# A change to a kernel

A Trainium2 kernel in raw Bass. Each change is traced through the code before it is run; then its result is given, and at the end why.

## The inputs

From the reference program:

~~~python
kernel_name = 'mk_flamingo_gated_d1_seqx_r4_1e1a6c'
~~~

The reference program's inputs, by name, type and shape:

~~~text
x: float32 [8, 256, 512]
ctx_2048: float32 [8, 256, 512]
g_xattn: float32 [1]
g_ffn: float32 [1]
L0_xattn_theta_w: float32 [128, 256]
L0_xattn_theta_b: float32 [128]
L0_xattn_phi_w: float32 [128, 256]
L0_xattn_phi_b: float32 [128]
L0_xattn_g_w: float32 [128, 256]
L0_xattn_g_b: float32 [128]
L0_xattn_ln_gamma: float32 [128, 512]
L0_xattn_ln_beta: float32 [128, 512]
L0_xattn_out_w: float32 [256, 128]
L0_xattn_out_b: float32 [256]
L0_ffn_w1: float32 [2048, 512]
L0_ffn_w2: float32 [2048, 512]
L0_ffn_w3: float32 [512, 2048]
~~~

## The kernel

This version passes the check below.

~~~python
from contextlib import ExitStack
import concourse.bass as bass
from concourse import mybir
F32 = mybir.dt.float32
BF16 = mybir.dt.bfloat16
F32R = mybir.dt.float32r
ALU = mybir.AluOpType
ACT = mybir.ActivationFunctionType
AX_X = mybir.AxisListType.X
P = 128
ROUND = 1.5 * 2.0 ** 23
LN_EPS = 1e-5
RMS_EPS = 1e-6
QUANT_EPS = 1e-5
QMAX = 127.0
class Tally:
    def __init__(self, sem):
        self.sem, self.n = sem, 0
    def inc(self, ins):
        ins.then_inc(self.sem, 1)
        self.n += 1
    def wait(self, eng):
        eng.wait_ge(self.sem, self.n)
def gated_cross_attention_bitffn(nc, x, ctx_in, gates_in, biases_in, theta_wt, phi_wt, g_wt, gamma, beta, out_wt, w1t, w2t, w3t,
                                 out):
    B, D, T = x.shape
    L = theta_wt.shape[1]
    FF = w1t.shape[1]
    DH = D // P
    TC = T // P
    NT = B * DH
    NU = NT // 2
    KI = T // P
    KF = FF // P
    FC = FF // 512
    WCOLS = KI * FF
    WCH = WCOLS // 4
    WP = WCOLS // 8
    HF = FF // 2
    assert L == P and D == 2 * P and T == 512 and B == 8 and FC == 4 and KF * T == WCOLS
    x_v = x.rearrange("b (h p) t -> b p h t", p=P)
    c_v = ctx_in.rearrange("b (h p) t -> b p h t", p=P)
    out_v = out.rearrange("b (h p) t -> p (b h) t", p=P)
    w_views = [w1t.rearrange("(k p) f -> p k f", p=P), w2t.rearrange("(k p) f -> p k f", p=P),
               w3t.rearrange("(k p) o -> p k o", p=P)]
    with ExitStack() as ctx:
        def sb(name, shape, dt=F32):
            return ctx.enter_context(nc.sbuf_tensor(name, shape, dt))
        def ps(name, shape, dt=F32):
            return ctx.enter_context(nc.psum_tensor(name, shape, dt))
        def sem(name):
            return ctx.enter_context(nc.semaphore(name))
        stage = sb("stage", [P, 2 * WCOLS])
        wq = sb("wq", [P, 3 * WCOLS], BF16)
        x2 = sb("x2", [P, NT * T])
        c_sb = sb("c_sb", [P, 2, DH, T])
        xn = sb("xn", [P, DH, T])
        th = sb("th", [P, 2, T], F32R)
        ph = sb("ph", [P, 2, T], F32R)
        gs = sb("gs", [P, 2, T])
        prob = sb("prob", [P, 2, TC, T])
        probT = sb("probT", [P, 2, T])
        hn = sb("hn", [P, T])
        theta_w = sb("theta_w", [P, DH, L])
        phi_w = sb("phi_w", [P, DH, L])
        g_w = sb("g_w", [P, DH, L])
        out_w = sb("out_w", [P, D])
        gam = sb("gam", [P, T])
        bet = sb("bet", [P, T])
        biases = sb("biases", [P, 3 + DH])
        gates = sb("gates", [P, 2])
        tg = sb("tg", [P, 2])
        ident = sb("ident", [P, P])
        identb = sb("identb", [P, P], BF16)
        avg = sb("avg", [P, P])
        neground = sb("neground", [P, 1])
        neghalf = sb("neghalf", [P, 2])
        xst = sb("xst", [P, DH, 6])
        xmv = sb("xmv", [P, DH, 2])
        xve = sb("xve", [P, DH])
        xrs = sb("xrs", [P, DH])
        nmax = sb("nmax", [P, TC])
        esum = sb("esum", [P, TC])
        rsum = sb("rsum", [P, TC])
        tst = sb("tst", [P, 6])
        tmv = sb("tmv", [P, 2])
        tsc = sb("tsc", [P, 8])
        wsum = sb("wsum", [P, 3, 8])
        wpart = sb("wpart", [P, 1])
        wmt = sb("wmt", [P, 1])
        winv = sb("winv", [P, 1])
        fk = sb("fk", [P, 3])
        y_odd = sb("y_odd", [P, 2, T])
        fst_u = sb("fst", [P, 2, 2, 6])
        fmv_u = sb("fmv", [P, 2, 2, 2])
        fsc_u = sb("fsc", [P, 2, 12, 2])
        s12 = sb("s12", [P, 2, 2, 2])
        m2 = sb("m2", [P, 2])
        ssq = sb("ssq", [P, 2])
        hsc = sb("hsc", [P, 8])
        dq = sb("dq", [P, 4])
        S1 = WCOLS
        y_sb = [stage[:, S1:S1 + WP].rearrange("p (k t) -> p k t", k=2), y_odd]
        xq = stage[:, S1 + WP:S1 + WP + T].bitcast(BF16)
        xT = [stage[:, S1 + WP + (1 + k) * T:S1 + WP + (2 + k) * T].bitcast(BF16) for k in range(2)]
        sil = [stage[:, S1 + WP + (3 + k) * T:S1 + WP + (4 + k) * T] for k in range(3)]
        h_sb = [stage[:, S1 + (4 + 2 * k) * WP:S1 + (6 + 2 * k) * WP] for k in range(2)]
        hq = [prob[:, k, 0:2].rearrange("p a t -> p (a t)").bitcast(BF16) for k in range(2)]
        hT = [prob[:, k, 2:4].rearrange("p a t -> p (a t)").bitcast(BF16) for k in range(2)]
        xo = [stage[:, 4 * WP + k * T:4 * WP + (k + 1) * T] for k in range(2)]
        junk = xn[:, :, :].rearrange("p h t -> p (h t)")
        banks = [ps(f"bank{n}", [P, 512]) for n in range(8)]
        b_th, b_ph, b_g, b_tx, b_at, b_st = banks[0], banks[1], banks[2], banks[3], banks[6], banks[7]
        b_pt = [banks[4], banks[5]]
        def b_sc(i, c):
            return banks[(4, 5, 6, 2)[c] if i == 0 else (0, 1, 0, 2)[c]]
        b_dn = [banks[3], banks[7]]
        pair0, pair1, pair2 = (banks[0], banks[1]), (banks[2], banks[6]), (banks[4], banks[5])
        def up_banks(n):
            if n < 8:
                return (pair0, pair1, pair0, pair2, pair0, pair2, pair0, pair2)[n]
            return (pair1, pair0, pair2)[(n - 8) % 3]
        (consts_loaded, theta_w_loaded, phi_w_loaded, g_w_loaded, small_loaded, ident_made, gates_ready, xvar_ready, xrstd_ready, xn_ready, cb_made,
         xc_made, proj_done, th_ready, ph_ready, g_ready, thl_ready, phl_ready, sc_done, smax_ready, exp_done, rsum_ready,
         pnorm_ready, pT_done, pT_ready, tx_done, lmean_ready, mu_done, dev_ready, var_done, txvar_ready, txrstd_ready,
         gam_done, hn_ready, z_ready, out_done, x2_ready, wabs_done, wpart_ready, wtot_done, winv_ready, wround_done,
         wq_done) = [sem(n) for n in (
            "consts_loaded", "theta_w_loaded", "phi_w_loaded", "g_w_loaded", "small_loaded", "ident_made", "gates_ready", "xvar_ready",
            "xrstd_ready", "xn_ready", "cb_made", "xc_made", "proj_done", "th_ready", "ph_ready", "g_ready", "thl_ready",
            "phl_ready", "sc_done", "smax_ready", "exp_done", "rsum_ready", "pnorm_ready", "pT_done", "pT_ready", "tx_done",
            "lmean_ready", "mu_done", "dev_ready", "var_done", "txvar_ready", "txrstd_ready", "gam_done", "hn_ready",
            "z_ready", "out_done", "x2_ready", "wabs_done", "wpart_ready", "wtot_done", "winv_ready", "wround_done",
            "wq_done")]
        x_loaded = [sem(f"x_loaded{b}") for b in range(B)]
        c_loaded = [sem(f"c_loaded{s}") for s in range(2)]
        w_loaded = [[sem(f"w_loaded{k}{c}") for c in range(4)] for k in range(2)]
        (fvar_ready, y_ready, fr_ready, fqs_ready, xq_ready, s12_ready, up1_done, up2_done,
         sil_done, hm_done, sq_done, hms_ready, hr_ready, qs_ready, hq_ready, dn_done, xo_ready, tail_a_ready, tail_q_ready,
         tail_t_done, tail_T_ready) = [sem(n) for n in (
            "fvar_ready", "y_ready", "fr_ready", "fqs_ready", "xq_ready", "s12_ready",
            "up1_done", "up2_done", "sil_done", "hm_done", "sq_done", "hms_ready", "hr_ready", "qs_ready", "hq_ready",
            "dn_done", "xo_ready", "tail_a_ready", "tail_q_ready", "tail_t_done", "tail_T_ready")]
        tail_q1_ready, tail_T1_ready = sem("tail_q1_ready"), sem("tail_T1_ready")
        xT_loaded = [sem(f"xT_loaded{k}") for k in range(2)]
        hT_loaded = [[sem(f"hT_loaded{k}{h}") for h in range(2)] for k in range(2)]
        xo_free = [sem(f"xo_free{k}") for k in range(2)]
        dve_chain, pool_chain = sem("dve_chain"), sem("pool_chain")
        NSMALL, NCONST = 2, 3
        block = ctx.enter_context(nc.Block())
        def piece(k, p):
            at = (k % 2) * WCOLS + p * WP
            return stage[:, at:at + WP]
        @block.sync
        def _(sp):
            def load_x(b):
                sp.dma_start(x2[:, 2 * b * T:2 * (b + 1) * T].rearrange("p (h t) -> p h t", h=DH), x_v[b])\
                    .then_inc(x_loaded[b], 16)
            def load_c(b):
                if b >= 2:
                    sp.wait_ge(xc_made, 2 * (b - 1))
                sp.dma_start(c_sb[:, b % 2], c_v[b]).then_inc(c_loaded[b % 2], 16)
            def load_weight(k, c):
                n = w_views[k].shape[1] // 4
                if k == 2:
                    sp.wait_ge(wq_done, 2 * c + 2)
                dst = stage[:, (k % 2) * WCOLS + c * WCH:(k % 2) * WCOLS + (c + 1) * WCH]
                sp.dma_start(dst.rearrange("p (k f) -> p k f", k=n), w_views[k][:, n * c:n * (c + 1), :])\
                    .then_inc(w_loaded[k % 2][c], 16)
            load_x(0)
            load_c(0)
            load_x(1)
            load_c(1)
            for c in range(4):
                load_weight(0, c)
            for dst, src in ((gam[:, :], gamma), (bet[:, :], beta), (out_w[:, :], out_wt)):
                sp.dma_start(dst, src).then_inc(consts_loaded, 16)
            load_x(2)
            load_weight(1, 0)
            load_weight(1, 1)
            load_c(2)
            load_weight(1, 2)
            load_weight(1, 3)
            load_x(3)
            load_c(3)
            load_x(4)
            load_x(5)
            load_c(4)
            load_x(6)
            load_x(7)
            load_weight(2, 0)
            load_c(5)
            load_weight(2, 1)
            load_weight(2, 2)
            load_c(6)
            load_weight(2, 3)
            load_c(7)
            def turn_x(u):
                sp.wait_ge(xq_ready, u + 1)
                if u >= 2:
                    sp.wait_ge(up2_done, 8 * (u - 1))
                sp.dma_start_transpose(xT[u % 2].rearrange("p (n r) -> p n r", r=P), xq).then_inc(xT_loaded[u % 2], 16)
            def turn_h(t):
                for half in range(2):
                    sp.wait_ge(hq_ready, 2 * t + half + 1)
                    if t >= 2 and half == 0:
                        sp.wait_ge(dn_done, t - 1)
                    lo, hi = half * HF, (half + 1) * HF
                    sp.dma_start_transpose(hT[t % 2][:, lo:hi].rearrange("p (n r) -> p n r", r=P), hq[t % 2][:, lo:hi])\
                        .then_inc(hT_loaded[t % 2][half], 16)
            def store(t):
                sp.wait_ge(xo_ready, t + 1)
                sp.dma_start(out_v[:, t:t + 1, :], xo[t % 2].rearrange("p (k t) -> p k t", k=1))\
                    .then_inc(xo_free[t % 2], 16)
            turn_x(0)
            turn_x(1)
            for t in range(1, NT):
                turn_h(t - 1)
                if t % 2 == 0 and t // 2 + 1 < NU:
                    turn_x(t // 2 + 1)
                if t >= 3:
                    store(t - 3)
            for t in range(NT - 3, NT):
                store(t)
            for k in range(2):
                sp.wait_ge(xo_free[k], 16 * NU)
        @block.gpsimd
        def _(pool):
            G = nc.gpsimd
            link = Tally(pool_chain)
            G.memset(ident[:, :], 0.0).then_inc(ident_made, 1)
            G.memset(identb[:, :], 0.0).then_inc(ident_made, 1)
            G.memset(avg[:, :], 1.0 / P).then_inc(ident_made, 1)
            G.memset(neghalf[:, :], -0.5).then_inc(ident_made, 1)
            G.memset(neground[:, :], -ROUND).then_inc(ident_made, 1)
            pool.wait_ge(ident_made, 5)
            for m in (ident, identb):
                G.affine_select(out=m[:, :], in_=m[:, :], compare_op=ALU.not_equal, fill=1.0, base=0,
                                pattern=[[-1, P]], channel_multiplier=1).then_inc(ident_made, 1)
            def power(dst, src):
                return G.tensor_tensor(dst, src, neghalf[:, 0:src.shape[1]], ALU.pow)
            def x_root(i):
                pool.wait_ge(xvar_ready, 2 * i + 2)
                if i >= 1:
                    pool.wait_ge(xn_ready, 2 * i)
                link.inc(G.tensor_scalar(xve[:, :], xmv[:, :, 1], LN_EPS, 1.0, ALU.add, ALU.mult))
                link.wait(pool)
                power(xrs[:, :], xve[:, :]).then_inc(xrstd_ready, 1)
            def tx_root(i):
                pool.wait_ge(txvar_ready, i + 1)
                power(tsc[:, 5:6], tsc[:, 4:5]).then_inc(txrstd_ready, 1)
            def normalise(i):
                pool.wait_ge(rsum_ready, i + 1)
                for c in range(TC):
                    G.tensor_scalar(prob[:, i % 2, c], prob[:, i % 2, c], rsum[:, c:c + 1], 1.0, ALU.mult, ALU.mult)\
                        .then_inc(pnorm_ready, 1)
            def gated_context(i):
                if i < 2:
                    pool.wait_ge(gates_ready, 1)
                pool.wait_ge(proj_done, 3 * i + 1)
                for o in range(DH):
                    at = c_sb[:, i % 2, o]
                    G.tensor_scalar(at, at, biases[:, 3 + o:4 + o], tg[:, 0:1], ALU.add, ALU.mult).then_inc(cb_made, 1)
            def weight_round(k, p):
                if p == 0:
                    pool.wait_ge(winv_ready, k + 1)
                G.tensor_scalar(piece(k, p), piece(k, p), winv[:, 0:1], ROUND, ALU.mult, ALU.add).then_inc(wround_done, 1)
            def rounds(k, lo, hi):
                for p in range(lo, hi):
                    weight_round(k, p)
            def prep_root(u):
                fmv, fsc = fmv_u[:, u % 2], fsc_u[:, u % 2]
                pool.wait_ge(fvar_ready, 2 * u + 2)
                link.inc(G.tensor_scalar(fsc[:, 0], fmv[:, :, 1], LN_EPS, 1.0, ALU.add, ALU.mult))
                link.wait(pool)
                link.inc(power(fsc[:, 1], fsc[:, 0]))
                link.wait(pool)
                link.inc(G.tensor_tensor(fsc[:, 4], fmv[:, :, 1], fsc[:, 1], ALU.mult))
                link.wait(pool)
                link.inc(G.tensor_tensor(fsc[:, 5], fsc[:, 4], fsc[:, 1], ALU.mult))
                link.wait(pool)
                link.inc(G.tensor_scalar(fsc[:, 2], fsc[:, 5], RMS_EPS, 1.0, ALU.add, ALU.mult))
                link.wait(pool)
                link.inc(power(fsc[:, 3], fsc[:, 2]))
                link.wait(pool)
                G.tensor_tensor(fsc[:, 7], fsc[:, 1], fsc[:, 3], ALU.mult).then_inc(fr_ready, 1)
            def prep_quant(u):
                y, fsc = y_sb[u % 2], fsc_u[:, u % 2]
                pool.wait_ge(fqs_ready, u + 1)
                for k in range(2):
                    link.inc(G.tensor_scalar(y[:, k], y[:, k], fsc[:, 11, k:k + 1], ROUND, ALU.mult, ALU.add))
                if u >= 1:
                    pool.wait_ge(xT_loaded[(u - 1) % 2], 16 * ((u - 1) // 2 + 1))
                link.wait(pool)
                G.tensor_scalar(xq, y[:, :, :].rearrange("p k t -> p (k t)"), -ROUND, 1.0, ALU.add, ALU.mult)\
                    .then_inc(xq_ready, 1)
            def root_h(t):
                pool.wait_ge(sq_done, 2 * t + 2)
                link.inc(G.tensor_tensor(hsc[:, 1:2], ssq[:, 0:1], ssq[:, 1:2], ALU.add))
                link.wait(pool)
                hms = G.tensor_scalar(hsc[:, 2:3], hsc[:, 1:2], 1.0 / FF, RMS_EPS, ALU.mult, ALU.add)
                hms.then_inc(hms_ready, 1)
                pool.wait_ge(hms_ready, t + 1)
                if t >= 1:
                    pool.wait_ge(qs_ready, t)
                power(hsc[:, 3:4], hsc[:, 2:3]).then_inc(hr_ready, 1)
            def quant_h(t):
                if t < 2:
                    pool.wait_ge(pT_done, 4 * (B - 1 + t))
                pool.wait_ge(qs_ready, t + 1)
                h = h_sb[t % 2]
                for half in range(2):
                    part = h[:, half * HF:(half + 1) * HF]
                    link.inc(G.tensor_scalar(part, part, hsc[:, 5:6], ROUND, ALU.mult, ALU.add))
                for half in range(2):
                    lo, hi = half * HF, (half + 1) * HF
                    if t >= 2:
                        pool.wait_ge(hT_loaded[t % 2][half], 16 * (t // 2))
                    pool.wait_ge(pool_chain, link.n - 1 + half)
                    G.tensor_scalar(hq[t % 2][:, lo:hi], h[:, lo:hi], -ROUND, 1.0, ALU.add, ALU.mult).then_inc(hq_ready, 1)
            x_root(0)
            gated_context(0)
            x_root(1)
            for i in range(1, B):
                normalise(i - 1)
                gated_context(i)
                if i + 1 < B:
                    x_root(i + 1)
                if i >= 2:
                    tx_root(i - 2)
                if i >= 6:
                    prep_root(i - 6)
                if i == 2:
                    rounds(0, 0, 4)
                elif i == 3:
                    rounds(0, 4, 8)
                elif i == 4:
                    rounds(1, 0, 4)
                elif i == 5:
                    rounds(1, 4, 8)
                elif i == 7:
                    prep_quant(0)
                    rounds(2, 0, 3)
                    prep_quant(1)
            normalise(B - 1)
            tx_root(B - 2)
            rounds(2, 3, 8)
            root_h(0)
            tx_root(B - 1)
            quant_h(0)
            for t in range(2, NT):
                u = t // 2 + 1
                root_h(t - 1)
                if t == 2:
                    prep_root(2)
                quant_h(t - 1)
                if t % 2 == 0 and u < NU:
                    prep_quant(u)
                if t % 2 == 1 and u + 1 < NU:
                    prep_root(u + 1)
            root_h(NT - 1)
        @block.scalar
        def _(act):
            A = nc.scalar
            def load_projection(dst, src, loaded):
                act.dma_start(dst[:, :, :], src.rearrange("(h p) l -> p h l", p=P)).then_inc(loaded, 16)
            load_projection(theta_w, theta_wt, theta_w_loaded)
            act.dma_start(biases[:, :], biases_in).then_inc(small_loaded, 16)
            act.dma_start(gates[:, :], gates_in.rearrange("(a n) -> a n", a=1).to_broadcast([P, 2]))\
                .then_inc(small_loaded, 16)
            load_projection(phi_w, phi_wt, phi_w_loaded)
            load_projection(g_w, g_wt, g_w_loaded)
            act.wait_ge(small_loaded, 16 * NSMALL)
            A.activation(tg[:, :], gates[:, :], ACT.Tanh).then_inc(gates_ready, 1)
            def weight_abs(k, p):
                if p % 2 == 0:
                    act.wait_ge(w_loaded[k % 2][p // 2], 16 * (k // 2 + 1))
                at = k * WCOLS + p * WP
                A.activation(wq[:, at:at + WP], piece(k, p), ACT.Abs, accum_out=wsum[:, k, p:p + 1]).then_inc(wabs_done, 1)
            def weight_sign(k, p):
                act.wait_ge(wround_done, 8 * k + p + 1)
                at = k * WCOLS + p * WP
                A.activation(wq[:, at:at + WP], piece(k, p), ACT.Sign, bias=neground[:, 0:1]).then_inc(wq_done, 1)
            M, S = weight_abs, weight_sign
            weight_work = {
                0: (None, None, None, None, (M, 0, 0), (M, 0, 1), None),
                1: ((M, 0, 2), (M, 0, 3), (M, 0, 4), None, (M, 0, 5), (M, 0, 6), (M, 0, 7)),
                2: ((M, 1, 0), (M, 1, 1), (M, 1, 2), (M, 1, 3), (M, 1, 4), (M, 1, 5), (M, 1, 6)),
                3: ((M, 1, 7), None, (S, 0, 0), (S, 0, 1), (S, 0, 2), None, (S, 0, 3)),
                4: ((S, 0, 4), (S, 0, 5), (S, 0, 6), (S, 0, 7), (M, 2, 0), (M, 2, 1), (M, 2, 2)),
                5: ((S, 1, 0), (S, 1, 1), (S, 1, 2), (S, 1, 3), (M, 2, 3), (M, 2, 4), (M, 2, 5)),
                6: ((S, 1, 4), (S, 1, 5), (S, 1, 6), (S, 1, 7), (M, 2, 6), (M, 2, 7), None),
                7: (None,) * 7,
            }
            def slot(i, n):
                if weight_work[i][n] is not None:
                    step, k, p = weight_work[i][n]
                    step(k, p)
            def theta_high(i):
                act.wait_ge(proj_done, 3 * i + 1)
                A.activation(th[:, 0], b_th[:, :], ACT.Identity, bias=biases[:, 0:1]).then_inc(th_ready, 1)
            def phi_high(i):
                act.wait_ge(proj_done, 3 * i + 2)
                A.activation(ph[:, 0], b_ph[:, :], ACT.Identity, bias=biases[:, 1:2]).then_inc(ph_ready, 1)
            def g_copy(i):
                act.wait_ge(proj_done, 3 * i + 3)
                A.copy(gs[:, i % 2], b_g[:, :]).then_inc(g_ready, 1)
            def relu(i):
                act.wait_ge(hn_ready, i + 1)
                A.activation(hn[:, :], hn[:, :], ACT.Relu).then_inc(z_ready, 1)
            def p_copy(i, c):
                act.wait_ge(pT_done, 4 * i + c + 1)
                A.copy(probT[:, c % 2], b_pt[c % 2][:, :]).then_inc(pT_ready, 1)
            def exp(i, c):
                act.wait_ge(smax_ready, 4 * i + c + 1)
                A.activation(prob[:, i % 2, c], b_sc(i, c)[:, :], ACT.Exp, bias=nmax[:, c:c + 1],
                             accum_out=esum[:, c:c + 1]).then_inc(exp_done, 1)
            def center(u):
                act.wait_ge(fvar_ready, 2 * u + 2)
                if u >= 2:
                    act.wait_ge(xq_ready, u - 1)
                for k in range(2):
                    A.activation(y_sb[u % 2][:, k], x2[:, (2 * u + k) * T:(2 * u + k + 1) * T], ACT.Identity, scale=-1.0,
                                 bias=fmv_u[:, u % 2, k, 0:1]).then_inc(y_ready, 1)
            def silu(t, c):
                n, u, k = 4 * t + c, t // 2, t % 2
                if c == 0 and k == 0:
                    act.wait_ge(s12_ready, 2 * u + 2)
                if n >= 3:
                    act.wait_ge(hm_done, n - 2)
                act.wait_ge(up1_done, n + 1)
                A.activation(sil[n % 3], up_banks(n)[0][:, :], ACT.Silu, scale=s12[:, u % 2, 0, k:k + 1]).then_inc(sil_done, 1)
            def square(t, half):
                act.wait_ge(hm_done, 4 * t + 2 * half + 2)
                if half == 0 and t >= 1:
                    act.wait_ge(hms_ready, t)
                A.activation(junk, h_sb[t % 2][:, half * HF:(half + 1) * HF], ACT.Square,
                             accum_out=ssq[:, half:half + 1]).then_inc(sq_done, 1)
            for i in range(B):
                slot(i, 0)
                slot(i, 1)
                theta_high(i)
                slot(i, 2)
                phi_high(i)
                slot(i, 3)
                g_copy(i)
                if i >= 1:
                    p_copy(i - 1, 0)
                    p_copy(i - 1, 1)
                exp(i, 0)
                if i >= 2:
                    relu(i - 2)
                slot(i, 4)
                exp(i, 1)
                if i >= 1:
                    p_copy(i - 1, 2)
                slot(i, 5)
                if i == B - 1:
                    center(1)
                exp(i, 2)
                if i >= 1:
                    p_copy(i - 1, 3)
                slot(i, 6)
                if i == B - 2:
                    center(0)
                exp(i, 3)
            silu(0, 0)
            weight_sign(2, 0)
            silu(0, 1)
            p_copy(B - 1, 0)
            p_copy(B - 1, 1)
            relu(B - 2)
            p_copy(B - 1, 2)
            square(0, 0)
            p_copy(B - 1, 3)
            weight_sign(2, 1)
            weight_sign(2, 2)
            silu(0, 2)
            weight_sign(2, 3)
            silu(0, 3)
            weight_sign(2, 4)
            square(0, 1)
            silu(1, 0)
            weight_sign(2, 5)
            silu(1, 1)
            relu(B - 1)
            square(1, 0)
            weight_sign(2, 6)
            silu(1, 2)
            weight_sign(2, 7)
            silu(1, 3)
            square(1, 1)
            center(2)
            for t in range(2, NT):
                u = t // 2 + 2
                silu(t, 0)
                silu(t, 1)
                square(t, 0)
                silu(t, 2)
                silu(t, 3)
                square(t, 1)
                if t % 2 == 1 and u < NU:
                    center(u)
            act.wait_ge(tail_a_ready, 1)
            for half in range(1):
                act.wait_ge(hT_loaded[1][half], 16 * (NU - 1))
            A.activation(hq[1][:, 0:HF], h_sb[1][:, 0:HF], ACT.Identity, bias=neground[:, 0:1]).then_inc(tail_q_ready, 1)
            act.wait_ge(tail_t_done, 1)
            A.copy(hT[1][:, 0:HF], banks[0][:, :].bitcast(BF16)).then_inc(tail_T_ready, 1)
        @block.vector
        def _(dve):
            V = nc.vector
            link = Tally(dve_chain)
            def x_tile(t):
                return x2[:, t * T:(t + 1) * T]
            def x_stats(b, o):
                if o == 0:
                    dve.wait_ge(x_loaded[b], 16)
                link.inc(V.bn_stats(xst[:, o], x_tile(2 * b + o)))
                if o == DH - 1:
                    link.wait(dve)
                    if b >= 1:
                        dve.wait_ge(xrstd_ready, b)
                    for k in range(DH):
                        V.bn_aggr(xmv[:, k], xst[:, k]).then_inc(xvar_ready, 1)
            def x_norm(b):
                dve.wait_ge(xvar_ready, 2 * b + 2)
                dve.wait_ge(xrstd_ready, b + 1)
                if b >= 1:
                    dve.wait_ge(proj_done, 3 * b)
                for o in range(DH):
                    V.tensor_scalar(xn[:, o], x_tile(2 * b + o), xmv[:, o, 0:1], xrs[:, o:o + 1], ALU.subtract, ALU.mult)\
                        .then_inc(xn_ready, 1)
            def residual(b):
                for o in range(DH):
                    dve.wait_ge(cb_made, 2 * b + o + 1)
                    V.tensor_tensor(x_tile(2 * b + o), c_sb[:, b % 2, o], x_tile(2 * b + o), ALU.add).then_inc(xc_made, 1)
            def low_part(i, dst, bank, column, high_ready, low_ready):
                dve.wait_ge(high_ready, i + 1)
                V.scalar_tensor_tensor(dst[:, 1], bank[:, :], biases[:, column:column + 1], dst[:, 0],
                                       ALU.add, ALU.subtract).then_inc(low_ready, 1)
            def row_max(i, c):
                dve.wait_ge(sc_done, 4 * i + c + 1)
                V.tensor_reduce(nmax[:, c:c + 1], b_sc(i, c)[:, :], AX_X, ALU.max, negate=True).then_inc(smax_ready, 1)
            def sum_inverse(i):
                dve.wait_ge(exp_done, 4 * i + 4)
                if i >= 1:
                    dve.wait_ge(pnorm_ready, 4 * i)
                V.reciprocal(rsum[:, :], esum[:, :]).then_inc(rsum_ready, 1)
            def tx_mean(i):
                dve.wait_ge(tx_done, i + 1)
                link.inc(V.bn_stats(tst[:, :], b_tx[:, :]))
                link.wait(dve)
                link.inc(V.bn_aggr(tmv[:, :], tst[:, :]))
                link.wait(dve)
                V.tensor_scalar(tsc[:, 0:1], tmv[:, 0:1], biases[:, 2:3], None, ALU.add).then_inc(lmean_ready, 1)
            def tx_dev(i):
                dve.wait_ge(mu_done, i + 1)
                dve.wait_ge(lmean_ready, i + 1)
                link.inc(V.tensor_scalar(tsc[:, 2:3], b_st[:, 0:1], tsc[:, 0:1], None, ALU.subtract))
                link.inc(V.tensor_scalar(tsc[:, 1:2], b_st[:, 0:1], -1.0, biases[:, 2:3], ALU.mult, ALU.add))
                dve.wait_ge(dve_chain, link.n - 1)
                V.tensor_scalar(tsc[:, 3:4], tsc[:, 2:3], tsc[:, 2:3], tmv[:, 1:2], ALU.mult, ALU.add).then_inc(dev_ready, 1)
            def tx_var(i):
                dve.wait_ge(var_done, i + 1)
                V.tensor_scalar(tsc[:, 4:5], b_st[:, 1:2], LN_EPS, None, ALU.add).then_inc(txvar_ready, 1)
            def tx_gamma(i):
                if i >= 1:
                    dve.wait_ge(out_done, 2 * i)
                link.wait(dve)
                V.scalar_tensor_tensor(hn[:, :], b_tx[:, :], tsc[:, 1:2], gam[:, :], ALU.add, ALU.mult).then_inc(gam_done, 1)
            def tx_norm(i):
                dve.wait_ge(txrstd_ready, i + 1)
                dve.wait_ge(gam_done, i + 1)
                V.scalar_tensor_tensor(hn[:, :], hn[:, :], tsc[:, 5:6], bet[:, :], ALU.mult, ALU.add).then_inc(hn_ready, 1)
            def add_out(i, o):
                dve.wait_ge(out_done, 2 * i + o + 1)
                dve.wait_ge(xc_made, 2 * i + o + 1)
                V.scalar_tensor_tensor(x_tile(2 * i + o), b_at[:, :], tg[:, 0:1], x_tile(2 * i + o), ALU.mult, ALU.add)\
                    .then_inc(x2_ready, 1)
            def weight_part(k):
                dve.wait_ge(wabs_done, 8 * k + 8)
                V.tensor_reduce(wpart[:, :], wsum[:, k], AX_X, ALU.add).then_inc(wpart_ready, 1)
            def weight_scale(k):
                dve.wait_ge(wtot_done, k + 1)
                link.inc(V.tensor_scalar(wmt[:, :], b_st[:, 4:5], 1.0 / WCOLS, QUANT_EPS, ALU.mult, ALU.max))
                link.wait(dve)
                link.inc(V.tensor_scalar(fk[:, k:k + 1], wmt[:, :], 1.0 / QMAX, tg[:, 1:2] if k == 2 else -1.0, ALU.mult, ALU.mult))
                if k >= 1:
                    dve.wait_ge(wround_done, 8 * k)
                V.reciprocal(winv[:, :], wmt[:, :]).then_inc(winv_ready, 1)
            def row_stats(u):
                if u >= 1:
                    dve.wait_ge(x2_ready, 4 * (u // 2) + 4 if u % 2 else 4 * (u // 2) + 2)
                for k in range(2):
                    link.inc(V.bn_stats(fst_u[:, u % 2, k], x_tile(2 * u + k)))
            def prep_mean(u):
                link.wait(dve)
                for k in range(2):
                    V.bn_aggr(fmv_u[:, u % 2, k], fst_u[:, u % 2, k]).then_inc(fvar_ready, 1)
            def prep_max(u, k):
                dve.wait_ge(y_ready, 2 * u + 1 + k)
                link.inc(V.tensor_reduce(fsc_u[:, u % 2, 6, k:k + 1], y_sb[u % 2][:, k], AX_X, ALU.max,
                                         apply_absolute_value=True))
            def prep_scale(u):
                fsc = fsc_u[:, u % 2]
                dve.wait_ge(fr_ready, u + 1)
                link.wait(dve)
                link.inc(V.tensor_tensor(fsc[:, 8], fsc[:, 6], fsc[:, 7], ALU.mult))
                link.wait(dve)
                link.inc(V.tensor_scalar(fsc[:, 9], fsc[:, 8], QUANT_EPS, None, ALU.max))
                link.wait(dve)
                link.inc(V.reciprocal(fsc[:, 10], fsc[:, 9]))
                V.tensor_scalar(s12[:, u % 2, 0], fsc[:, 9], fk[:, 0:1], None, ALU.mult).then_inc(s12_ready, 1)
                V.tensor_scalar(s12[:, u % 2, 1], fsc[:, 9], fk[:, 1:2], None, ALU.mult).then_inc(s12_ready, 1)
                link.wait(dve)
                V.scalar_tensor_tensor(fsc[:, 11], fsc[:, 10], QMAX, fsc[:, 7], ALU.mult, ALU.mult).then_inc(fqs_ready, 1)
            def hmul(t, c):
                n, u, k = 4 * t + c, t // 2, t % 2
                dve.wait_ge(up2_done, n + 1)
                dve.wait_ge(sil_done, n + 1)
                if c == 0 and k == 0:
                    dve.wait_ge(s12_ready, 2 * u + 2)
                if c == 0 and t >= 2:
                    dve.wait_ge(hq_ready, 2 * (t - 1))
                V.scalar_tensor_tensor(h_sb[k][:, c * 512:(c + 1) * 512], up_banks(n)[1][:, :], s12[:, u % 2, 1, k:k + 1],
                                       sil[n % 3], ALU.mult, ALU.mult).then_inc(hm_done, 1)
            def absmax(t, half):
                dve.wait_ge(hm_done, 4 * t + 2 * half + 2)
                link.inc(V.tensor_reduce(m2[:, half:half + 1], h_sb[t % 2][:, half * HF:(half + 1) * HF], AX_X, ALU.max,
                                         apply_absolute_value=True))
            def hidden_max(t):
                link.wait(dve)
                link.inc(V.tensor_scalar(hsc[:, 0:1], m2[:, 0:1], m2[:, 1:2], None, ALU.max))
            def hidden_scale(t):
                dve.wait_ge(hr_ready, t + 1)
                link.wait(dve)
                link.inc(V.tensor_scalar(hsc[:, 4:5], hsc[:, 0:1], hsc[:, 3:4], QUANT_EPS, ALU.mult, ALU.max))
                link.wait(dve)
                link.inc(V.reciprocal(hsc[:, 6:7], hsc[:, 4:5]))
                link.inc(V.tensor_scalar(dq[:, t % 4:t % 4 + 1], hsc[:, 4:5], fk[:, 2:3], None, ALU.mult))
                dve.wait_ge(dve_chain, link.n - 1)
                V.scalar_tensor_tensor(hsc[:, 5:6], hsc[:, 6:7], QMAX, hsc[:, 3:4], ALU.mult, ALU.mult).then_inc(qs_ready, 1)
            def down(t):
                dve.wait_ge(dn_done, t + 1)
                if t >= 2:
                    dve.wait_ge(xo_free[t % 2], 16 * (t // 2))
                V.scalar_tensor_tensor(xo[t % 2], b_dn[t % 2][:, :], dq[:, t % 4:t % 4 + 1], x_tile(t), ALU.mult, ALU.add)\
                    .then_inc(xo_ready, 1)
            for o in range(DH):
                x_stats(0, o)
            x_norm(0)
            for i in range(B):
                if i == 1:
                    dve.wait_ge(gates_ready, 1)
                    dve.wait_ge(consts_loaded, 16 * NCONST)
                if i >= 1:
                    sum_inverse(i - 1)
                if i >= 2:
                    tx_mean(i - 2)
                if i >= 3:
                    add_out(i - 3, 1)
                if i + 1 < B:
                    x_stats(i + 1, 0)
                low_part(i, th, b_th, 0, th_ready, thl_ready)
                if i in (2, 4, 7):
                    weight_part({2: 0, 4: 1, 7: 2}[i])
                if i + 1 < B:
                    x_stats(i + 1, 1)
                low_part(i, ph, b_ph, 1, ph_ready, phl_ready)
                if i >= 2:
                    tx_dev(i - 2)
                    tx_gamma(i - 2)
                residual(i)
                row_max(i, 0)
                if i >= 2:
                    tx_var(i - 2)
                if i in (2, 4, 7):
                    weight_scale({2: 0, 4: 1, 7: 2}[i])
                if i == B - 1:
                    prep_max(0, 0)
                    prep_max(0, 1)
                if i >= 2:
                    tx_norm(i - 2)
                row_max(i, 1)
                if i + 1 < B:
                    x_norm(i + 1)
                else:
                    prep_scale(0)
                row_max(i, 2)
                if i == B - 1:
                    prep_max(1, 0)
                    prep_max(1, 1)
                if i >= 2:
                    add_out(i - 2, 0)
                if i == B - 1:
                    prep_scale(1)
                if i == 5:
                    row_stats(0)
                    prep_mean(0)
                elif i == 6:
                    row_stats(1)
                    prep_mean(1)
                row_max(i, 3)
            sum_inverse(B - 1)
            tx_mean(B - 2)
            add_out(B - 3, 1)
            tx_dev(B - 2)
            tx_gamma(B - 2)
            hmul(0, 0)
            tx_var(B - 2)
            hmul(0, 1)
            tx_norm(B - 2)
            absmax(0, 0)
            add_out(B - 2, 0)
            tx_mean(B - 1)
            add_out(B - 2, 1)
            hmul(0, 2)
            tx_dev(B - 1)
            tx_gamma(B - 1)
            hmul(0, 3)
            tx_var(B - 1)
            absmax(0, 1)
            hidden_max(0)
            hmul(1, 0)
            tx_norm(B - 1)
            hidden_scale(0)
            hmul(1, 1)
            absmax(1, 0)
            hmul(1, 2)
            add_out(B - 1, 0)
            hmul(1, 3)
            add_out(B - 1, 1)
            absmax(1, 1)
            hidden_max(1)
            row_stats(2)
            prep_mean(2)
            for t in range(2, NT):
                even, odd = t % 2 == 0 and t // 2 + 1 < NU, t % 2 == 1 and t // 2 + 2 < NU
                hmul(t, 0)
                hidden_scale(t - 1)
                hmul(t, 1)
                if odd:
                    row_stats(t // 2 + 2)
                absmax(t, 0)
                if odd:
                    prep_mean(t // 2 + 2)
                if even:
                    prep_max(t // 2 + 1, 0)
                    prep_max(t // 2 + 1, 1)
                hmul(t, 2)
                if t >= 3:
                    down(t - 3)
                if even:
                    prep_scale(t // 2 + 1)
                hmul(t, 3)
                absmax(t, 1)
                hidden_max(t)
            hidden_scale(NT - 1)
            dve.wait_ge(qs_ready, NT)
            h = h_sb[1]
            V.tensor_scalar(h[:, 0:HF], h[:, 0:HF], hsc[:, 5:6], ROUND, ALU.mult, ALU.add).then_inc(tail_a_ready, 1)
            link.inc(V.tensor_scalar(h[:, HF:], h[:, HF:], hsc[:, 5:6], ROUND, ALU.mult, ALU.add))
            dve.wait_ge(hT_loaded[1][1], 16 * (NU - 1))
            link.wait(dve)
            V.tensor_scalar(hq[1][:, HF:], h[:, HF:], -ROUND, 1.0, ALU.add, ALU.mult).then_inc(tail_q1_ready, 1)
            down(NT - 3)
            dve.wait_ge(tail_t_done, 2)
            V.tensor_copy(hT[1][:, HF:], banks[1][:, :].bitcast(BF16)).then_inc(tail_T1_ready, 1)
            down(NT - 2)
            down(NT - 1)
        @block.tensor
        def _(pe):
            mm, tr = nc.tensor.matmul, nc.tensor.transpose
            def theta(i):
                if i == 0:
                    pe.wait_ge(theta_w_loaded, 16)
                elif i == 1:
                    pe.wait_ge(thl_ready, 1)
                else:
                    pe.wait_ge(exp_done, 4 * i - 1)
                pe.wait_ge(c_loaded[i % 2], 16 * (i // 2 + 1))
                for h in range(DH):
                    last = mm(b_th[:, :], theta_w[:, h], c_sb[:, i % 2, h], start=h == 0, stop=h == DH - 1)
                last.then_inc(proj_done, 1)
            def phi(i):
                if i == 0:
                    pe.wait_ge(phi_w_loaded, 16)
                elif i == 1:
                    pe.wait_ge(phl_ready, 1)
                pe.wait_ge(xn_ready, 2 * i + 2)
                for h in range(DH):
                    last = mm(b_ph[:, :], phi_w[:, h], xn[:, h], start=h == 0, stop=h == DH - 1)
                last.then_inc(proj_done, 1)
            def g(i):
                if i == 0:
                    pe.wait_ge(g_w_loaded, 16)
                else:
                    pe.wait_ge(exp_done, 4 * i)
                for c in range(TC):
                    for h in range(DH):
                        last = mm(b_g[:, c * P:(c + 1) * P], xn[:, h, c * P:(c + 1) * P], g_w[:, h],
                                  start=h == 0, stop=h == DH - 1)
                last.then_inc(proj_done, 1)
            def scores(i, c):
                if c == 0:
                    pe.wait_ge(thl_ready, i + 1)
                    pe.wait_ge(phl_ready, i + 1)
                elif c == 2 and i >= 1:
                    pe.wait_ge(exp_done, 4 * i + 1)
                elif c == 3:
                    pe.wait_ge(g_ready, i + 1)
                for n, (a, b) in enumerate(((0, 0), (0, 1), (1, 0))):
                    last = mm(b_sc(i, c)[:, :], th[:, a, c * P:(c + 1) * P], ph[:, b], start=n == 0, stop=n == 2)
                last.then_inc(sc_done, 1)
            def turn_p(i, c):
                if i == 0 and c == 0:
                    pe.wait_ge(ident_made, 7)
                if c == 0:
                    pe.wait_ge(pnorm_ready, 4 * i + 4)
                if 4 * i + c >= 2:
                    pe.wait_ge(pT_ready, 4 * i + c - 1)
                for tc in range(TC):
                    last = tr(b_pt[c % 2][:, tc * P:(tc + 1) * P], prob[:, i % 2, tc, c * P:(c + 1) * P], ident[:, :])
                last.then_inc(pT_done, 1)
            def values(i, c):
                pe.wait_ge(pT_ready, 4 * i + c + 1)
                if c == 0 and i >= 1:
                    pe.wait_ge(gam_done, i)
                last = mm(b_tx[:, :], gs[:, i % 2, c * P:(c + 1) * P], probT[:, c % 2], start=c == 0, stop=c == TC - 1)
                if c == TC - 1:
                    last.then_inc(tx_done, 1)
            def out_proj(i, o):
                if i == 0 and o == 0:
                    pe.wait_ge(consts_loaded, 16 * NCONST)
                if i == B - 2 and o == 0:
                    pe.wait_ge(hm_done, 2)
                if 2 * i + o >= 1:
                    pe.wait_ge(x2_ready, 2 * i + o)
                if o == 0:
                    pe.wait_ge(z_ready, i + 1)
                mm(b_at[:, :], out_w[:, o * P:(o + 1) * P], hn[:, :], start=True, stop=True).then_inc(out_done, 1)
            def mean_mm(i, weight=None):
                pe.wait_ge(lmean_ready, i + 1)
                if i >= 1:
                    pe.wait_ge(txvar_ready, i)
                if weight is not None:
                    pe.wait_ge(winv_ready, weight + 1)
                mm(b_st[:, 0:1], avg[:, :], tsc[:, 0:1], start=True, stop=True).then_inc(mu_done, 1)
            def var_mm(i):
                pe.wait_ge(dev_ready, i + 1)
                mm(b_st[:, 1:2], avg[:, :], tsc[:, 3:4], start=True, stop=True).then_inc(var_done, 1)
            def weight_total(k, i):
                pe.wait_ge(wpart_ready, k + 1)
                pe.wait_ge(txvar_ready, i - 1)
                mm(b_st[:, 4:5], avg[:, :], wpart[:, :], start=True, stop=True).then_inc(wtot_done, 1)
            def up(t, c):
                n = 4 * t + c
                if n == 0:
                    pe.wait_ge(exp_done, 4 * B - 1)
                    pe.wait_ge(wq_done, 16)
                elif n == 1:
                    pe.wait_ge(exp_done, 4 * B)
                    pe.wait_ge(x2_ready, 2 * (B - 2))
                elif n == 2:
                    pe.wait_ge(hm_done, 1)
                elif n == 3:
                    pe.wait_ge(pT_ready, 4 * B)
                elif n < 8:
                    pe.wait_ge(hm_done, n - 1)
                elif n == 8:
                    pe.wait_ge(x2_ready, 2 * B)
                else:
                    pe.wait_ge(hm_done, n - 2)
                if c == 0 and t % 2 == 0:
                    pe.wait_ge(xT_loaded[(t // 2) % 2], 16 * (t // 4 + 1))
                turned = xT[(t // 2) % 2]
                for w, (bank, done) in enumerate(zip(up_banks(n), (up1_done, up2_done))):
                    for q in range(KI):
                        at = w * WCOLS + q * FF + c * 512
                        row = ((t % 2) * KI + q) * P
                        last = mm(bank[:, :], turned[:, row:row + P], wq[:, at:at + 512], start=q == 0, stop=q == KI - 1)
                    last.then_inc(done, 1)
            def down(t):
                if t == 0:
                    pe.wait_ge(gam_done, B)
                    pe.wait_ge(wq_done, 24)
                elif t == 1:
                    pe.wait_ge(txvar_ready, B)
                else:
                    pe.wait_ge(xo_ready, t - 1)
                for q in range(KF):
                    if q % (KF // 2) == 0:
                        half = q // (KF // 2)
                        if t < NT - 1:
                            pe.wait_ge(hT_loaded[t % 2][half], 16 * (t // 2 + 1))
                        else:
                            pe.wait_ge((tail_T_ready, tail_T1_ready)[half], 1)
                    at = 2 * WCOLS + q * T
                    last = mm(b_dn[t % 2][:, :], hT[t % 2][:, q * P:(q + 1) * P], wq[:, at:at + T], start=q == 0, stop=q == KF - 1)
                last.then_inc(dn_done, 1)
            for i in range(B):
                theta(i)
                phi(i)
                if i >= 2:
                    mean_mm(i - 2, {3: 0, 5: 1}.get(i))
                g(i)
                if i >= 1:
                    turn_p(i - 1, 0)
                scores(i, 0)
                if i >= 2:
                    var_mm(i - 2)
                if i in (2, 4, 7):
                    weight_total({2: 0, 4: 1, 7: 2}[i], i)
                if i >= 1:
                    turn_p(i - 1, 1)
                    values(i - 1, 0)
                scores(i, 1)
                if i >= 1:
                    turn_p(i - 1, 2)
                    values(i - 1, 1)
                scores(i, 2)
                if i >= 2:
                    out_proj(i - 2, 0)
                if i >= 1:
                    turn_p(i - 1, 3)
                    values(i - 1, 2)
                scores(i, 3)
                if i >= 1:
                    values(i - 1, 3)
                if i >= 2:
                    out_proj(i - 2, 1)
            up(0, 0)
            mean_mm(B - 2, 2)
            up(0, 1)
            var_mm(B - 2)
            turn_p(B - 1, 0)
            turn_p(B - 1, 1)
            values(B - 1, 0)
            turn_p(B - 1, 2)
            values(B - 1, 1)
            out_proj(B - 2, 0)
            turn_p(B - 1, 3)
            values(B - 1, 2)
            values(B - 1, 3)
            out_proj(B - 2, 1)
            up(0, 2)
            up(0, 3)
            mean_mm(B - 1)
            up(1, 0)
            var_mm(B - 1)
            up(1, 1)
            up(1, 2)
            out_proj(B - 1, 0)
            up(1, 3)
            out_proj(B - 1, 1)
            for t in range(2, NT):
                for c in range(FC):
                    up(t, c)
                down(t - 2)
            down(NT - 2)
            for half in range(2):
                pe.wait_ge((tail_q_ready, tail_q1_ready)[half], 1)
                for n in range(KF // 2):
                    at = (half * KF // 2 + n) * P
                    last = tr(banks[half][:, :].bitcast(BF16)[:, n * P:(n + 1) * P], hq[1][:, at:at + P], identb[:, :])
                last.then_inc(tail_t_done, 1)
            down(NT - 1)
def kernel(**inputs):
    import numpy as np
    import concourse.bacc as bacc
    from concourse.bass_utils import run_bass_kernel_spmd
    p = "L0_xattn_"
    arrays = {
        "x": inputs["x"], "ctx_in": inputs["ctx_2048"],
        "gates_in": np.concatenate([inputs["g_xattn"], inputs["g_ffn"]]),
        "biases_in": np.transpose(np.concatenate([inputs[p + n] for n in ("theta_b", "phi_b", "g_b", "out_b")])
                                  .reshape(-1, P)),
        "theta_wt": np.transpose(inputs[p + "theta_w"]), "phi_wt": np.transpose(inputs[p + "phi_w"]),
        "g_wt": np.transpose(inputs[p + "g_w"]),
        "gamma": inputs[p + "ln_gamma"], "beta": inputs[p + "ln_beta"],
        "out_wt": np.transpose(inputs[p + "out_w"]),
        "w1t": np.transpose(inputs["L0_ffn_w1"]), "w2t": np.transpose(inputs["L0_ffn_w2"]),
        "w3t": np.transpose(inputs["L0_ffn_w3"]),
    }
    arrays = {name: np.ascontiguousarray(a) for name, a in arrays.items()}
    nc = bacc.Bacc("TRN2", target_bir_lowering=False, num_devices=1)
    args = [nc.dram_tensor(f"{name}_dram", a.shape, mybir.dt.from_np(a.dtype), kind="ExternalInput").ap()
            for name, a in arrays.items()]
    out = nc.dram_tensor("out_dram", arrays["x"].shape, F32, kind="ExternalOutput").ap()
    gated_cross_attention_bitffn(nc, *args, out)
    r = run_bass_kernel_spmd(nc, [{f"{name}_dram": a for name, a in arrays.items()}], core_ids=[0])
    return r.results[0]["out_dram"]
~~~

## The check

Each version is built for the chip and then run in the instruction-level simulator with its race detector on. The run must end, and the outputs must be finite and agree with the reference within bounds. A version can fail by a data race, a semaphore race, a deadlock, NaN or inf, wrong values, a read of memory that it has not written, or a refusal by the build. The simulator fills memory that was never written with NaN and refuses most reads of bytes that still belong to an earlier tile. The race detector takes semaphore waits and drains, with what follows from them, as order. Queue order serves between TensorE's matmuls and transposes, except in the row-tile case below; on another engine it does not order a compute instruction's write after an earlier compute instruction's read, whatever the distance. It also counts as data races, when nothing orders them, two engines on one PSUM bank and 32-partition quadrant, reads included; two matmuls from different row tiles of one tiling mode into one bank and quadrant; and two Pool instructions in which different Q7 cores both read or both write the same 16 partitions, the cores being counted from each operand's start partition. A wait on an engine's compute instruction covers its earlier compute instructions. Most reads of SBUF or PSUM bytes last written under another tensor's name are refused, padding included.

## Change 1, to the kernel above

~~~diff
--- before.py
+++ after.py
@@ -851,7 +851,7 @@
                 mm(b_st[:, 1:2], avg[:, :], tsc[:, 3:4], start=True, stop=True).then_inc(var_done, 1)
             def weight_total(k, i):
                 pe.wait_ge(wpart_ready, k + 1)
-                pe.wait_ge(txvar_ready, i - 1)
+                pe.wait_ge(txvar_ready, i - 2)
                 mm(b_st[:, 4:5], avg[:, :], wpart[:, :], start=True, stop=True).then_inc(wtot_done, 1)
             def up(t, c):
                 n = 4 * t + c
@@ -919,11 +919,11 @@
                     turn_p(i - 1, 2)
                     values(i - 1, 1)
                 scores(i, 2)
-                if i >= 2:
-                    out_proj(i - 2, 0)
                 if i >= 1:
                     turn_p(i - 1, 3)
                     values(i - 1, 2)
+                if i >= 2:
+                    out_proj(i - 2, 0)
                 scores(i, 3)
                 if i >= 1:
                     values(i - 1, 3)
~~~

### Trace

1. Hunk by hunk.
 - Hunk 1: in `weight_total(k, i)`, the PE wait on `txvar_ready` falls from `i - 1` to `i - 2`. The matmul behind it writes `b_st[:, 4:5]`, which is `banks[7]`, and increments `wtot_done`.
 - Hunk 2: in the PE loop, `out_proj(i - 2, 0)` (reads `hn` and `out_w`, writes `banks[6]`, increments `out_done`) moves behind `turn_p(i - 1, 3)` (bank 5, `pT_done`) and `values(i - 1, 2)` (bank 3).

2. Hunk 1: who uses bank 7 around it. On the PE, iteration i issues `mean_mm(i - 2)` to column 0, `var_mm(i - 2)` to column 1, then `weight_total` for i in (2, 4, 7). On DVE, `tx_dev(i - 2)` reads `b_st[:, 0:1]`, `tx_var(i - 2)` reads `b_st[:, 1:2]`, and `weight_scale` reads `b_st[:, 4:5]`. Each `tx_var` adds one to `txvar_ready`, so `tx_var(i - 2)` brings it to i - 1.

3. Trip i = 2, k = 0. The old wait was `txvar_ready >= 1`, meaning `tx_var(0)` had finished. The new wait is `>= 0`, which passes at once. Could the other wait, `wpart_ready >= 1`, cover the read? `weight_part(0)` sits in the DVE loop after `low_part(i, th, ...)`, ahead of `tx_dev(0)`, `tx_gamma(0)`, `residual(2)`, `row_max(2, 0)` and `tx_var(0)`. Its increment comes from an earlier instruction than the read, so it covers nothing of `tx_var(0)`.

4. Does the preceding PE work cover it? `var_mm(0)` waits `dev_ready >= 1`, set by the last instruction of `tx_dev(0)`. That closes the column 0 reads, which come before `tx_var(0)`. `scores(2, 0)` waits `thl_ready` and `phl_ready` at 3, both also earlier on DVE. No PE wait before `weight_total(0, 2)` therefore names anything at or after `tx_var(0)`.

5. Is there order the other way, with the read behind the matmul? `tx_var(0)` waits `var_done >= 1`, incremented by `var_mm(0)`, the matmul just before `weight_total`. DVE waits on `wtot_done` only in `weight_scale(0)`, after `tx_var(0)`. So the DVE read of column 1 and the PE write of column 4 are unordered both ways. Both touch bank 7 on all four quadrants. The Trainium skill's PSUM page says collisions go by bank and quadrant even when the columns are disjoint, and that semaphores must guard them. This is a data race.

6. Later trips. At i = 4 the new wait is 2, while `tx_var(2)` makes 3. At i = 7 the wait is 5, while `tx_var(5)` makes 6. The earlier `mean_mm(i - 2)` already waited `txvar_ready >= i - 2`, so the changed wait adds nothing to it. The same gap recurs, since `weight_part(1)` and `weight_part(2)` also precede their `tx_var`.

7. Hunk 2: can the move close a cycle? At i = 2, `turn_p(1, 3)` needs `pT_ready >= 6` and `values(1, 2)` needs `pT_ready >= 7`. That seventh copy, `p_copy(1, 2)`, follows `exp(2, 1)` on ACT, which needs `row_max(2, 1)`. DVE reaches `row_max(2, 1)` after `tx_norm(0)`, well before `add_out(0, 0)`, the consumer of the moved matmul. `relu(0)` needs only `hn_ready`. No cycle at i = 2.

8. Last trip, i = 7: `p_copy(6, 2)` again follows `exp(7, 1)`. `center(1)` and `exp(7, 2)` come after it, and `scores(7, 2)` was already issued ahead of the move. DVE meets `prep_max(1, ...)` and then `add_out(5, 0)`, for which `out_proj(5, 0)` comes once `values(6, 2)` is through. Nothing on that path needs `out_done` 11. It finishes.

9. Did the crossed pair lean on a wait inside `out_proj`? `turn_p(i - 1, 3)` overwrites bank 5 after its own `pT_ready >= 4(i-1)+2`, hence after the copy of c = 1. `values(i - 1, 2)` accumulates in bank 3, begun at c = 0 behind `gam_done >= i - 1`, so `tx_gamma(i - 2)` has read it. `out_proj(i - 2, 0)` keeps `x2_ready >= 2(i-2)` for bank 6 and `z_ready >= i - 1` for `hn`. It is still ahead of `out_proj(i - 2, 1)`, so `out_done` counts stay in order. Hunk 2 holds.

10. Weighing: the values in columns 1 and 4 would be right if timing were kind, and no count is short of its target. The forecast rests on the unordered pair in bank 7, `tx_var(0)` against `weight_total(0, 2)`, present on every schedule and met first at i = 2. The race detector should report it.

Verdict before the run: it fails with a data race (chance of passing: 3 in 100).

### Result

The version failed with a data race.

~~~text
PsumBankConflict: PSUM bank conflict (core 0): DVE READ(bank7) and the earlier PE WRITE(bank7) both use PSUM bank 7, partitions 0-31, and nothing orders them: the earlier instruction is PE instruction #90 and engine DVE is only synchronized with PE instructions through #89.
Prior Instruction I-2649 :  PE Matmult wait:S[txvar_ready]>=0 out=[dt.float32@bank7_set+4:[[512, 128], [1, 1]]] in=[dt.float32@wpart_set:[[1, 128], [1, 1]], dt.float32@avg_set:[[128, 128], [1, 128]]] start_tensor_calc=True stop_tensor_calc=True tile_size=(128, 128) tile_position=(0, 0)  update:S[wtot_done]++1
Current Instruction I-1492 : DVE TensorScalarPtr wait:S[var_done]>=1 out=[dt.float32@tsc_set+4:[[8, 128], [1, 1]]] in=[dt.float32@bank7_set+1:[[512, 128], [1, 1]], 0.00001] op0=AluOpType.add reverse0=False op1=AluOpType.bypass reverse1=False apply_transpose=False is_tensor_scalar_addr=False is_scalar_tensor_tensor=False is_tensor_tensor_scan=False negate_second_output=False  update:S[txvar_ready]++1
~~~

## Trying a fix

Step 5 found this fault, at the trip of step 3. PE I-2649, waiting `txvar_ready` >= 0, is `weight_total(0, 2)`; DVE I-1492, synchronized only through PE #89, is `tx_var(0)`. The repair restores `i - 1`, which also covers the trips i = 4 and i = 7.

~~~diff
--- before.py
+++ after.py
@@ -852,5 +852,5 @@
             def weight_total(k, i):
                 pe.wait_ge(wpart_ready, k + 1)
-                pe.wait_ge(txvar_ready, i - 2)
+                pe.wait_ge(txvar_ready, i - 1)
                 mm(b_st[:, 4:5], avg[:, :], wpart[:, :], start=True, stop=True).then_inc(wtot_done, 1)
             def up(t, c):
~~~

`weight_total` again starts after `tx_var(i - 2)` has read bank 7. DVE reaches that read before `weight_scale`, needing only `var_done` from the preceding matmul, so no cycle arises. The moved `out_proj(i - 2, 0)` stays. Its own waits guard bank 6 and `hn`, and `p_copy(i - 1, 2)` needs nothing behind `add_out(i - 2, 0)`. A hidden fault in the new order is the remaining, small risk. Chance of passing: 96 in 100.

The patched version passed the check.

The run confirms that the one restored count removes the reported race and that the moved `out_proj(i - 2, 0)` passes with it; the patched version was not run on a chip. The patch cures the fault and gives up the lowered wait, so only the second hunk remains. Another place to mend would be DVE: with `weight_part` issued behind `tx_var(i - 2)`, `wpart_ready` would cover the read. No run tested that.

## Why change 1 failed

The deciding rule comes from the Trainium skill's PSUM page: different engines must be kept apart by bank and quadrant, even where their columns are disjoint. Before the change, the PE wait on `tx_var(i - 2)` supplied that order. A chip would be harmed if the two overlap in time: the page reports `PSUM_COLLISION` and wrong read data for a TensorE write against a VectorE read. No chip run is shown.

The trace in hindsight. The forecast was right, and by the real cause. Steps 3 to 5 decided it, and the message bears them out.

The run stopped at the first conflict, so the later trips of step 6 were not reached; its counts agree with the code. Steps 7 to 9 clear the move of `out_proj(i - 2, 0)`. The patched version keeps that move and passed, which settles it for the simulator.

To carry over. When a wait that guards a PSUM write is lowered or removed, find which accesses by other engines to that bank and quadrant the dropped count stood for, in other columns too. Then check whether another wait still orders the write after each of them, or each of them after the write.
